# A change to a kernel

A Trainium2 kernel in raw Bass. Each change is traced through the code before it is run; then its result is given, and at the end why.

## The inputs

From the reference program:

~~~python
kernel_name = 'mk_decoder_preln_d2_seqx_r8_17c77f'
~~~

The reference program's inputs, by name, type and shape:

~~~text
x: float32 [32, 128, 128]
ctx_2048: float32 [32, 128, 256]
mask_BxS2_fk1: float32 [32, 128]
mask_BxS2_if0: int32 [32, 128]
L0_attn_w_qkv: float32 [8, 16, 48]
L0_attn_w_proj: float32 [8, 16, 16]
L0_attn_b_proj: float32 [128]
L0_xattn_W_src: float32 [256, 256]
L0_xattn_b_src: float32 [256]
L0_xattn_W_tgt: float32 [128, 128]
L0_xattn_b_tgt: float32 [128]
L0_xattn_W_out: float32 [128, 256]
L0_xattn_b_out: float32 [128]
L0_ffn_gate_W: float32 [128, 8]
L0_ffn_gate_b: float32 [8]
L0_ffn_W1: float32 [8, 128, 256]
L0_ffn_b1: float32 [8, 256]
L0_ffn_W2: float32 [8, 256, 128]
L0_ffn_b2: float32 [8, 128]
L0_ffn_ln_gamma: float32 [128]
L0_ffn_ln_beta: float32 [128]
L1_attn_W_in: float32 [548, 128]
L1_attn_conv_w: float32 [288, 4]
L1_attn_conv_b: float32 [288]
L1_attn_dt_bias: float32 [4]
L1_attn_A_log: float32 [4]
L1_attn_D: float32 [4]
L1_attn_norm_w: float32 [256]
L1_attn_W_out: float32 [128, 256]
L1_xattn_W_in: float32 [128, 128]
L1_xattn_b_in: float32 [128]
L1_xattn_g_res: float32 [128]
L1_xattn_g_init: float32 [256]
L1_ffn_U1: float32 [128, 32]
L1_ffn_V1: float32 [32, 512]
L1_ffn_b1: float32 [512]
L1_ffn_U2: float32 [512, 32]
L1_ffn_V2: float32 [32, 128]
L1_ffn_b2: float32 [128]
~~~

## The kernel

This version passes the check below. Parts that the changes do not touch are left out, as marked.

~~~python
from contextlib import ExitStack
import numpy as np
import concourse.bass as bass
from concourse import mybir
F32 = mybir.dt.float32
BF16 = mybir.dt.bfloat16
I32 = mybir.dt.int32
U32 = mybir.dt.uint32
ACT = mybir.ActivationFunctionType
ALU = mybir.AluOpType
AX = mybir.AxisListType
B, S, D, DC = 32, 128, 128, 256
G = 4
NG = B // G
GT = G * S
# ... lines 16 to 18 left out
E, HID = 8, 256
EC = HID // 128
DI, NS, HM, HP = 256, 16, 4, 64
TAPS = 4
# ... lines 23 to 36 stand in the diff
def places(cols):
    at, out = 0, {}
    for name, n in cols:
        out[name] = (at, at + n)
        at += n
    return out, at
# ... lines 43 to 52 stand in the diff
            return stack.enter_context(nc.sbuf_tensor(name, shape, dt))
        by_sem = []
        def sem(name, n=1):
            s = stack.enter_context(nc.semaphore(name))
            by_sem.append((s, n))
            return s
        def counter(g):
            def at(s, c):
                n = [k for t, k in by_sem if t is s][0]
                return g * n + c
            return at
        bank = [stack.enter_context(nc.psum_tensor(f"bank{i}", [128, 512], F32)) for i in range(8)]
        FB, BB = bank[0:4], bank[4:8]
        def seqs(b):
            return b[:, :].rearrange("p (b c) -> p b c", b=G)
        def cols(b):
            return slice(128 * b, 128 * b + 128)
# ... lines 70 to 76 stand in the diff
        tri = sb("tri", [128, 128])
        after = sb("after", [128, 128])
        tri_bf = sb("tri_bf", [128, 128], BF16)
        decay = sb("decay", [128, 128])
# ... lines 81 to 87 stand in the diff
        neg_a = sb("neg_a", [128, HM])
        gb = sb("gb", [128, 128])
        woutn = sb("woutn", [128, 2, 128])
        winn = sb("winn", [128, 128])
        def w(name, k=None, n=128):
            a, b = W_AT[name]
            return W[:, a:b] if k is None else W[:, a + k * n:a + (k + 1) * n]
        def wp(name, k=0):
            return WP[:, P_AT[name][0] + k:P_AT[name][0] + k + 1]
        def wr(name):
# ... lines 98 to 100 left out
        X = sb("X", [128, G, D])
# ... lines 102 to 115 left out
        PT = sb("PT", [128, 2, 4, 128])
        base = PT[:, 0, 0, :]
# ... lines 118 to 132 left out
        lsh = sb("lsh", [128, G, E])
        lex = sb("lex", [128, G, E])
# ... lines 135 to 140 stand in the diff
        OH = sb("OH", [128, G, 128], BF16)
        bnd = sb("bnd", [128, G, 128], BF16)
        csq = SM[:].rearrange("p a b c -> p (a b) c").rearrange("p (b k) c -> p b (k c)", k=2)
        css = sb("css", [128, G])
        cr = sb("cr", [128, G])
        XL = sb("XL", [128, G, D])
# ... lines 147 to 159 stand in the diff
        X3 = sb("X3", [128, G, D])
        xp = sb("xp", [128, 3, G, S + TAPS - 1])
        u = sb("u", [128, 3, G, S])
        th = sb("th", [128, 3, G, S])
        xs = sb("xs", [128, 2, G, S])
# ... lines 165 to 173 left out
        R = RE[:, 0:2, :].rearrange("p b (h t) -> p b h t", h=HM)
# ... lines 175 to 184 left out
        X4 = f1
        X4b = sb("X4b", [128, G, D])
        q6 = sb("q6", [128, G])
# ... lines 188 to 196 stand in the diff
        x_loaded, c_loaded, m_loaded, l_loaded, mt_loaded, stored = (
            sem(n, 16) for n in ("x_loaded", "c_loaded", "m_loaded", "l_loaded", "mt_loaded", "stored"))
        class Norms:
            def __init__(self, part, n):
# ... lines 201 to 208 left out
                self.xn_ready = sem(part + "_xn_ready", n)
                self.xt_psum = sem(part + "_xt_psum", 3)
                self.xt_ready = sem(part + "_xt_ready", 3)
        NF, NB = Norms("front", 3), Norms("back", 4)
# ... lines 213 to 222 left out
        neg_ready, bm_ready = sem("neg_ready"), sem("bm_ready")
        k1_psum, k1_ready, q1_psum, q1_ready = (sem(n, 2) for n in ("k1_psum", "k1_ready", "q1_psum", "q1_ready"))
# ... lines 225 to 241 stand in the diff
        conv_step, th_ready, bc_ready, xs_ready = sem("conv_step", 12), sem("th_ready", 3), sem("bc_ready", 2), sem("xs_ready", 2)
# ... lines 243 to 253 left out
        qf_psum, qf_ready, x6_psum, x6_ready = sem("qf_psum"), sem("qf_ready"), sem("x6_psum"), sem("x6_ready")
# ... lines 255 to 264 left out
        def run(engine, front, back):
# ... lines 266 to 268 left out
            alone(back(NG - 1), BACK_STAGES)
# ... lines 270 to 276 stand in the diff
                sp.dma_start(X[:], x_t[:, bass.ds(g * G, G), :]).then_inc(x_loaded, 16)
            def load_rest(g):
                sp.dma_start(C[:], c_t[:, bass.ds(g * G, G), :]).then_inc(c_loaded, 16)
                sp.dma_start(MT[:], m_t[:, bass.ds(g * G, G)]).then_inc(mt_loaded, 16)
                sp.dma_start(MB[:], mask[bass.ds(g * G, G), :].unsqueeze(0).broadcast_to([128, G, S])
                             ).then_inc(m_loaded, 16)
                sp.dma_start(LT[:], l_t[:, bass.ds(g * G, G)]).then_inc(l_loaded, 16)
            def load_next(g):
                at = counter(g)
                sp.wait_ge(NF.xn_ready, at(NF.xn_ready, 1))
# ... lines 287 to 303 left out
        def _(pool):
            pg = nc.gpsimd
            nconst = [0]
            def const(ins):
                nconst[0] += 1
                ins.then_inc(const_pool, 1)
                pool.wait_ge(const_pool, nconst[0])
# ... lines 311 to 314 left out
            for out_, step, sign, op in ((ident, 1, -1, ALU.is_equal), (tri, 1, -1, ALU.is_ge),
                                         (tri_bf, 1, -1, ALU.is_ge), (after, -1, 1, ALU.is_gt)):
                const(pg.affine_select(out=out_[:], in_=ones, pattern=[[step, 128]], compare_op=op,
                                       fill=0.0, base=0, channel_multiplier=sign))
            const(pg.iota(iota_row[:], pattern=[[1, 128]], base=0, channel_multiplier=0,
                          allow_small_or_imprecise_dtypes=True))
            const(pg.iota(iota_part1[:], pattern=[[0, 1]], base=1, channel_multiplier=1,
                          allow_small_or_imprecise_dtypes=True))
            const(pg.iota(base, pattern=[[1, 128]], base=0, channel_multiplier=-1,
                          allow_small_or_imprecise_dtypes=True))
            const(pg.tensor_scalar(base, base, 0.0, None, ALU.max))
            const(pg.memset(decay[:], float(-np.expm1(-PATCH_EPS))))
# ... lines 327 to 340 stand in the diff
                pool.wait_ge(N.ve_ready, at(N.ve_ready, k + 1))
                return pg.tensor_tensor(N.rstd[:], N.vs[:], halfneg[:, 0:G], ALU.pow)
            def front(g, first):
                at, prev = counter(g), counter(g - 1)
                pool.wait_ge(x_loaded, at(x_loaded, 16))
                pg.tensor_tensor(xb[:], X[:], over_g(wr("bproj")), ALU.add).then_inc(xb_ready, 1)
                inverse_std(at, NF, 0).then_inc(NF.rstd_ready, 1)
# ... lines 348 to 352 left out
                pg.tensor_tensor(cr[:], css[:], eps[:, 0:G], ALU.add).then_inc(cr_ready, 1)
                pool.wait_ge(cr_ready, at(cr_ready, 1))
                pg.tensor_tensor(cr[:], cr[:], halfneg[:, 0:G], ALU.pow).then_inc(cr_ready, 1)
# ... lines 356 to 358 left out
                pg.tensor_tensor(X1b[:], X1[:], over_g(wr("bout")), ALU.add).then_inc(xb_ready, 1)
                inverse_std(at, NF, 1).then_inc(NF.rstd_ready, 1)
# ... lines 361 to 363 left out
                if not first:
# ... lines 365 to 375 stand in the diff
                yield
                inverse_std(at, NB, 1).then_inc(NB.rstd_ready, 1)
                for _ in range(6):
                    yield
                pool.wait_ge(dA_ready, at(dA_ready, 1))
                for b in range(G):
                    if b >= 2:
                        pool.wait_ge(seg_psum, at(seg_psum, b - 1))
                    pg.tensor_tensor(R[:, b % 2, :, :], tri[:, :].unsqueeze(1).broadcast_to([128, HM, 128]),
                                     dA[:, b, :].unsqueeze(2).broadcast_to([128, HM, 128]),
                                     ALU.mult).then_inc(r_ready, 1)
# ... lines 387 to 406 left out
                pg.tensor_tensor(q6[:], NB.rstd[:], NB.rstd[:], ALU.mult).then_inc(r6_step, 1)
                pool.wait_ge(r6_step, at(r6_step, 2))
                pg.tensor_tensor(NB.vs[:], q6[:], NB.mv[:, :, 1], ALU.mult).then_inc(r6_step, 1)
                pool.wait_ge(r6_step, at(r6_step, 3))
                pg.tensor_tensor(q6[:], NB.vs[:], eps[:, 0:G], ALU.add).then_inc(r6_step, 1)
                pool.wait_ge(r6_step, at(r6_step, 4))
                pg.tensor_tensor(q6[:], q6[:], halfneg[:, 0:G], ALU.pow).then_inc(r6_step, 1)
                pool.wait_ge(r6_step, at(r6_step, 5))
                pg.tensor_tensor(NB.rstd[:], NB.rstd[:], q6[:], ALU.mult).then_inc(NB.rstd_ready, 1)
                for _ in range(4):
                    yield
# ... lines 418 to 430 stand in the diff
                def copy_xt(k, src, dst=XT):
                    act.wait_ge(NF.xt_psum, at(NF.xt_psum, k + 1))
                    ac.copy(dst[:], src[:, :]).then_inc(NF.xt_ready, 1)
                def exps(j0, n, scale):
                    for t in range(n + 3):
                        j = t - 2
                        if 0 <= j < n:
# ... lines 438 to 440 left out
                            ac.activation(PT[:, j % 2, :, :], FB[2][:, :], ACT.Exp, scale=scale).then_inc(pt_ready, 1)
# ... lines 442 to 461 left out
                ac.copy(AT[:], FB[2][:, :]).then_inc(at_ready, 1)
# ... lines 463 to 472 left out
                ac.copy(AT[:], FB[0][:, :]).then_inc(at_ready, 1)
                yield
# ... lines 475 to 482 stand in the diff
                ac.activation(lex[:], lsh[:], ACT.Exp).then_inc(lex_ready, 1)
# ... lines 484 to 489 left out
                if not first:
                    act.wait_ge(x5_psum, prev(x5_psum, 1))
                ac.copy(dp[:], seqs(FB[1])).then_inc(dp_ready, 1)
                yield
            def back(g):
                at = counter(g)
# ... lines 496 to 516 stand in the diff
                yield
# ... lines 518 to 521 left out
                ac.copy(xp[0:64, 2, :, TAPS - 1:], seqs(BB[2])[0:64]).then_inc(xp_ready, 1)
                yield
                for k in range(2):
                    act.wait_ge(xp_psum, at(xp_psum, k + 2))
                    ac.copy(xp[:, k, :, TAPS - 1:], seqs(BB[k])).then_inc(xp_ready, 1)
                act.wait_ge(dt_step, at(dt_step, 2))
                ac.activation(dte[:], dta[:], ACT.Exp).then_inc(dte_ready, 1)
# ... lines 529 to 572 left out
                for k in range(4):
                    act.wait_ge(hf_psum, at(hf_psum, k + 1))
                    ac.activation(HF[:, k, :], BB[k % 3][:, :], ACT.Gelu_apprx_tanh,
                                  bias=wp("bff1", k)).then_inc(hf_ready, 1)
# ... lines 577 to 580 left out
            run(act, front, back)
# ... lines 582 to 588 stand in the diff
            v.tensor_scalar(gb[:], wr("ginit"), float(np.exp(-PATCH_EPS)), None, ALU.mult).then_inc(const_vec, 1)
            dve.wait_ge(const_act, 1)
            v.tensor_scalar(neg_a[:], neg_a[:], -1.0, None, ALU.mult).then_inc(const_vec, 1)
            dve.wait_ge(const_vec, 5)
            dve.wait_ge(const_pool, N_CONST)
            carried = [0]
            def carry():
                k = carried[0] % 32
                carried[0] += 1
                v.memset(mark[:, k:k + 1], 0.0)
            def statistics(at, N, k, src):
                for b in range(G):
                    v.bn_stats(N.bst[:, b, :], src[:, b, :]).then_inc(N.bn_done, 1)
# ... lines 602 to 612 left out
            def front(g, first):
                at, prev = counter(g), counter(g - 1)
                links = [0]
                def link(ins):
                    links[0] += 1
                    ins.then_inc(link_sem, 1)
                    dve.wait_ge(link_sem, at(link_sem, links[0]))
# ... lines 620 to 630 left out
                def maxima(j0, n):
                    for t in range(n + 3):
                        if t < n:
# ... lines 634 to 637 left out
                            v.tensor_reduce(m, sc, AX.X, ALU.max).then_inc(max_ready, 1)
# ... lines 639 to 641 left out
                            v.tensor_tensor(SM[:, t % 2, :, :], sc, m.unsqueeze(2).broadcast_to([128, 4, 128]),
                                            ALU.subtract).then_inc(sm_ready, 1)
# ... lines 644 to 649 stand in the diff
                v.tensor_scalar(negrow[:], MB[:].rearrange("p b t -> p (b t)"), 0.0, -BIG, ALU.is_equal, ALU.mult
# ... lines 651 to 667 left out
                    v.scalar_tensor_tensor(KT[:, i, :], FB[i][:, :], wp("bk1", i),
                                           MB[:].rearrange("p b t -> p (b t)"), ALU.add, ALU.mult).then_inc(k1_ready, 1)
# ... lines 670 to 692 left out
                    v.scalar_tensor_tensor(QT[:, i, :], FB[i][:, :], wp("bq1", i),
                                           MB[:].rearrange("p b t -> p (b t)"), ALU.add, ALU.mult).then_inc(q1_ready, 1)
# ... lines 695 to 723 left out
                for r in range(2):
                    for b in range(G):
                        ins = v.tensor_scalar(oh[:, r, b, :], iota_row[:, 0:E], topf[:, b, r:r + 1], None, ALU.is_equal)
                ins.then_inc(oh_ready, 1)
# ... lines 728 to 740 stand in the diff
                link(v.tensor_tensor(lsh[:], lex[:], oh[:, 1, :, :], ALU.mult))
                link(v.tensor_reduce(l2[:], lsh[:], AX.X, ALU.add))
                link(v.tensor_tensor(gv[:, 1, :], l2[:], gv[:, 0, :], ALU.mult))
# ... lines 744 to 749 stand in the diff
                v.tensor_tensor(bi[:], bi[:], bw[:], ALU.add).then_inc(bi_step, 1)
# ... lines 751 to 764 left out
                if not first:
                    dve.wait_ge(x5_psum, prev(x5_psum, 1))
# ... lines 767 to 770 left out
                assert links[0] == LINKS, links
# ... lines 772 to 802 stand in the diff
                normed(at, NB, 0, f1, YN)
                dve.wait_ge(NB.xn_ready, at(NB.xn_ready, 1))
                v.tensor_tensor(f1[:], YN[:], over_g(wr("gamma")), ALU.mult).then_inc(gamma_done, 1)
                dve.wait_ge(gamma_done, at(gamma_done, 1))
                dve.wait_ge(xb_ready, at(xb_ready, 3))
                v.tensor_tensor(X3[:], f1[:], X2b[:], ALU.add).then_inc(x3_ready, 1)
# ... lines 809 to 815 left out
                def convolve(q, k):
# ... lines 817 to 819 left out
                    cw = P_AT["cw"][0] + TAPS * k
                    v.tensor_scalar(uk, xp[0:n, k, :, 0:S], WP[0:n, cw:cw + 1], wp("cb", k)[0:n], ALU.mult, ALU.add
                                    ).then_inc(conv_step, 1)
# ... lines 823 to 926 left out
                v.tensor_copy(Pt, BB[3][0:RANK, :]).then_inc(p_ready, 1)
# ... lines 928 to 931 left out
                v.tensor_copy(Qt, BB[3][0:RANK, :]).then_inc(qf_ready, 1)
# ... lines 933 to 936 left out
                v.tensor_tensor(X6[:], seqs(BB[3]), X5b[:], ALU.add).then_inc(x6_ready, 1)
                yield
            run(dve, front, back)
# ... lines 940 to 946 stand in the diff
                for b in range(G):
                    ins = nc.tensor.transpose(dst[:, cols(b)], src[:, b, :], ident[:])
                return ins
            def front(g, first):
                at, prev = counter(g), counter(g - 1)
                def attention(j0, n, width, values):
                    for t in range(n + 3):
                        if t < n:
                            i, q = t // 4, Q * (t % 4)
                            dst = FB[t % 2]
                            if t >= 2:
                                pe.wait_ge(sm_ready, at(sm_ready, j0 + t - 1))
                            if n == H1:
                                mm(dst[:, :], ones_bf[q:q + 1, :], negrow[q:q + 1, :], start=True, stop=False,
                                   skip_group_check=True)
# ... lines 962 to 1060 left out
                pe.wait_ge(NF.xn_ready, at(NF.xn_ready, 3))
                turn(FB[2], XL).then_inc(NF.xt_psum, 1)
                yield
                pe.wait_ge(NF.xt_ready, at(NF.xt_ready, 3))
                for b in range(G):
                    ins = mm(FB[0][:, E * b:E * b + E], XLT[:, cols(b)], w("gate"), start=True, stop=True)
# ... lines 1067 to 1076 stand in the diff
                yield
                pe.wait_ge(ohj_ready, at(ohj_ready, 1))
# ... lines 1079 to 1083 left out
                for b in range(G):
                    ins = mm(FB[2][:, cols(b)], bnd[:, b, :], tri_bf[:], start=True, stop=True)
# ... lines 1086 to 1134 stand in the diff
                yield
                pe.wait_ge(NB.xn_ready, at(NB.xn_ready, 2))
# ... lines 1137 to 1142 left out
                mm(BB[2][:, :], w("bc"), YNT[:], start=True, stop=True).then_inc(xp_psum, 1)
                yield
                for k in range(2):
                    mm(BB[k][:, :], w("xs", k), YNT[:], start=True, stop=True).then_inc(xp_psum, 1)
# ... lines 1147 to 1236 left out
def layout(i):
    f = np.float32
    Wt = np.zeros((128, W_N), f)
    Pc = np.zeros((128, P_N), f)
    def put(name, a, k=0):
        at = W_AT[name][0] + k
        Wt[:a.shape[0], at:at + a.shape[1]] = a
    def col(name, a, k=0):
        Pc[:a.shape[0], P_AT[name][0] + k] = a
# ... lines 1246 to 1251 left out
        at = 128 * (h // 4) + Q * (h % 4)
# ... lines 1253 to 1256 left out
    src, tgt = i["L0_xattn_W_src"].T, i["L0_xattn_W_tgt"].T
    for h in range(H1):
# ... lines 1259 to 1264 left out
        Pc[r:r + D1, P_AT["bq1"][0] + n] = i["L0_xattn_b_tgt"][mine]
    w_out = i["L0_xattn_W_out"].T
    for k in range(2):
# ... lines 1268 to 1278 stand in the diff
    put("bc", m_in[:, 2 * DI:2 * DI + NS], 0)
    put("bc", m_in[:, 2 * DI + NS:2 * DI + 2 * NS], 32)
    put("dt", m_in[:, 2 * DI + 2 * NS:])
    cw, cb = i["L1_attn_conv_w"], i["L1_attn_conv_b"]
    for k, (rows, at) in enumerate([(slice(0, 128), 0), (slice(128, 256), 0), (slice(256, 272), 0)]):
# ... lines 1284 to 1297 left out
    for k in range(4):
        put("u2", i["L1_ffn_U2"][128 * k:128 * k + 128], RANK * k)
        col("bff1", i["L1_ffn_b1"][128 * k:128 * k + 128], k)
    rows = [i["L0_attn_b_proj"], i["L0_xattn_b_src"][128:], i["L0_xattn_b_out"], i["L0_ffn_gate_b"],
# ... lines 1302 to 1314 stand in the diff
        a = np.ascontiguousarray(a)
# ... lines 1316 to 1321 left out
~~~

## The check

Each version is built for the chip and then run in the instruction-level simulator with its race detector on. The run must end, and the outputs must be finite and agree with the reference within bounds. A version can fail by a data race, a semaphore race, a deadlock, NaN or inf, wrong values, a read of memory that it has not written, or a refusal by the build. The simulator fills memory that was never written with NaN and refuses most reads of bytes that still belong to an earlier tile. The race detector takes semaphore waits and drains, with what follows from them, as order. Queue order serves between TensorE's matmuls and transposes, except in the row-tile case below; on another engine it does not order a compute instruction's write after an earlier compute instruction's read, whatever the distance. It also counts as data races, when nothing orders them, two engines on one PSUM bank and 32-partition quadrant, reads included; two matmuls from different row tiles of one tiling mode into one bank and quadrant; and two Pool instructions in which different Q7 cores both read or both write the same 16 partitions, the cores being counted from each operand's start partition. A wait on an engine's compute instruction covers its earlier compute instructions. Most reads of SBUF or PSUM bytes last written under another tensor's name are refused, padding included.

## Change 1, to the kernel above

~~~diff
--- before.py
+++ after.py
@@ -23,14 +23,20 @@
 FF, RANK = 512, 32
 LN_EPS = 1e-5
 PATCH_EPS = 1e-3
-N_CONST = 18
-FRONT_STAGES, BACK_STAGES = 57, 69
+N_CONST = 21
+FRONT_STAGES, BACK_STAGES = 57, 71
+SB = 128
+NBLK = GT // SB + E - 1
+RING = 4
+PIECES = [(0, 4), (4, 8), (8, NBLK)]
 BIG = 1e30
+T_W1, T_W2, T_B1, T_B2 = 0, HID, HID + EC * 128, HID + EC * 128 + EC
+T_N = T_B2 + 128
 W_COLS = [("q0", 4 * 128), ("k0", 4 * 128), ("v0", 128), ("proj", 128),
           ("k1", 2 * 2 * 128), ("v1", 2 * 128), ("q1", 2 * 128), ("out1", 2 * 128), ("gate", E),
-          ("w1", E * HID), ("w2", E * EC * 128), ("z", DI), ("xs", DI), ("bc", 128), ("dt", HM),
+          ("z", DI), ("xs", DI), ("bc", 128), ("dt", HM),
           ("mout", 2 * 128), ("win", 128), ("u1", RANK), ("u2", 4 * RANK)]
-P_COLS = [("bk1", 2), ("bq1", 2), ("b1", E * EC), ("cw", 3 * TAPS), ("cb", 3), ("bff1", 4),
+P_COLS = [("bk1", 2), ("bq1", 2), ("cw", 3 * TAPS), ("cb", 3), ("bff1", 4),
           ("normw", 2), ("gres", 1)]
 R_COLS = [("bproj", 128), ("bv1", 128), ("bout", 128), ("gateb", E), ("gamma", 128), ("beta", 128),
           ("dtb", HM), ("alog", HM), ("dskip", HM), ("bin", 128), ("ginit", 128), ("bff2", 128)]
@@ -43,10 +49,12 @@
 W_AT, W_N = places(W_COLS)
 P_AT, P_N = places(P_COLS)
 R_AT, R_N = places(R_COLS)
-def build(nc, x, ctx_in, mask, m_t, l_t, w_in, w_p, w_r, w_b2, w_v1, w_v2, out):
+def build(nc, x, ctx_in, mask, m_t, l_t, w_in, w_p, w_r, w_experts, w_v1, w_v2, out):
     x_t = x.rearrange("b t d -> t b d")
     c_t = ctx_in.rearrange("b t d -> t b d")
     o_t = out.rearrange("b t d -> t b d")
+    slots_x = nc.dram_tensor("slots_x", (NBLK * SB, D), F32).ap()
+    slots_y = nc.dram_tensor("slots_y", (NBLK * SB, D), F32).ap()
     stack = ExitStack()
     with stack:
         def sb(name, shape, dt=F32):
@@ -70,7 +78,6 @@
         W = sb("W", [128, W_N])
         WP = sb("WP", [128, P_N])
         WR = sb("WR", [128, R_N])
-        B2 = sb("B2", [E, 128])
         V1w = sb("V1w", [RANK, FF])
         V2w = sb("V2w", [RANK, 128])
         ident = sb("ident", [128, 128])
@@ -81,7 +88,10 @@
         ones_bf = sb("ones_bf", [128, 128], BF16)
         iota_row = sb("iota_row", [128, 128])
         iota_part1 = sb("iota_part1", [128, 1])
-        big_e = sb("big_e", [E, E, 128], BF16)
+        ones_f = sb("ones_f", [128, 128])
+        below = sb("below", [128, E, E])
+        filled = sb("filled", [128, GT // SB])
+        carry_at = sb("carry_at", [1, 32])
         halfneg = sb("halfneg", [128, 16])
         eps = sb("eps", [128, 16])
         mark = sb("mark", [1, 32])
@@ -135,6 +145,16 @@
         lsum = sb("lsum", [128, G])
         l2 = sb("l2", [128, G])
         oh = sb("oh", [128, 2, G, E])
+        ne = sb("ne", [128, 2, E])
+        full = sb("full", [128, 2, E, GT // SB])
+        nblk = sb("nblk", [128, 2, E])
+        endm = sb("endm", [128, 2, E, E])
+        endb = sb("endb", [128, 2, E])
+        start = sb("start", [128, 2, G, E])
+        at_e = sb("at_e", [128, 2, G, E])
+        slot = sb("slot", [128, 2, G])
+        le = sb("le", [128, 2, NBLK, E])
+        eb = sb("eb", [128, 2, NBLK])
         lf = sb("lf", [128, G])
         bi = sb("bi", [128, G])
         bw = sb("bw", [128, G])
@@ -147,13 +167,17 @@
         XLT = sb("XLT", [128, GT])
         X2b = sb("X2b", [128, G, D])
         gv = sb("gv", [128, 2, G])
-        ohT = sb("ohT", [E, 2, GT])
-        ohM = sb("ohM", [E, 2, GT], BF16)
+        pos = sb("pos", [128, 2, G], U32)
+        rows = sb("rows", [128, 2, NBLK], U32)
         sel = sb("sel", [128, G, 128])
         dp = sb("dp", [128, G, 128])
-        HS = sb("HS", [128, 3, GT])
-        boostT = sb("boostT", [128, GT])
-        eoT = sb("eoT", [128, GT])
+        wt = sb("wt", [128, RING, T_N])
+        xg = sb("xg", [128, NBLK, D])
+        xgT = sb("xgT", [128, NBLK, SB])
+        HS = sb("HS", [128, 3, EC, SB])
+        yo = sb("yo", [128, NBLK, D])
+        eo = sb("eo", [128, G, D])
+        boost = sb("boost", [128, G, D])
         f1 = sb("f1", [128, G, D])
         YN = sb("YN", [128, G, D])
         YNT = sb("YNT", [128, GT])
@@ -188,9 +212,10 @@
         X5 = X3
         X5b = X4b
         Pt = YNT[0:RANK, :]
-        Qt = boostT[0:RANK, :]
+        Qt = boost[0:RANK, :, :].rearrange("r b t -> r (b t)")
         X6 = sb("X6", [128, G, D])
         once = stack.enter_context(nc.semaphore("weights_loaded"))
+        slots_zeroed = stack.enter_context(nc.semaphore("slots_zeroed"))
         const_pool = stack.enter_context(nc.semaphore("pool_constants"))
         const_vec = stack.enter_context(nc.semaphore("vector_constants"))
         const_act = stack.enter_context(nc.semaphore("scalar_constants"))
@@ -225,17 +250,22 @@
         v1_psum, v1_part, v1_ready = sem("v1_psum"), sem("v1_part"), sem("v1_ready")
         gate_psum, lsh_ready, lex_ready, oh_ready = (
             sem(n) for n in ("gate_psum", "lsh_ready", "lex_ready", "oh_ready"))
-        oh_psum, ohm_ready = sem("oh_psum", 2), sem("ohm_ready", 2)
+        pos_ready, rows_ready = sem("pos_ready"), sem("rows_ready")
         lf_copied, bi_step, ohj_ready, cs_psum, nb_psum, bnd_ready, plug_psum, sel_ready = (
             sem(n, k) for n, k in (("lf_copied", 1), ("bi_step", 3), ("ohj_ready", 1), ("cs_psum", 1),
                                    ("nb_psum", 1), ("bnd_ready", 1), ("plug_psum", 1), ("sel_ready", 1)))
         css_ready, cr_ready, cu_ready, dp_psum, dp_ready = (
             sem(n, k) for n, k in (("css_ready", G), ("cr_ready", 2), ("cu_ready", 1), ("dp_psum", 1), ("dp_ready", 1)))
-        LINKS = 9
+        LINKS = 25
         link_sem = sem("gate_link", LINKS)
-        NH = 2 * E * EC
-        h_psum, h_act, h_vec, hs_used = sem("h_psum", NH), sem("h_act", NH // 2), sem("h_vec", NH // 2), sem("hs_used", NH)
-        eo_ready, boost_ready, et_psum, f_ready = sem("eo_ready", 2), sem("boost_ready"), sem("et_psum", 2), sem("f_ready", 2)
+        x_scattered, y_stored, eo_loaded = sem("x_scattered", 2 * G * 16), sem("y_stored", 2 * 3 * 16), sem("eo_loaded", 2 * G * 16)
+        xg_loaded = [sem(f"xg_loaded{k}", 2 * 16) for k in range(3)]
+        w_loaded = [sem(f"w_loaded{k}", 16 * len(range(k, 2 * NBLK, RING))) for k in range(RING)]
+        xg_psum, xg_ready = sem("xg_psum", 6), sem("xg_ready", 6)
+        NE, NO = 2 * ((NBLK + 1) // 2), 2 * (NBLK // 2)
+        h_psum, h_act, h_vec, y_psum, yo_ready = (
+            sem("h_psum", 2 * NBLK), sem("h_act", NE), sem("h_vec", NO), sem("y_psum", 2 * NBLK), sem("yo_ready", 2 * NBLK))
+        boost_ready, f_ready = sem("boost_ready"), sem("f_ready", 2)
         gamma_done, x3_ready = sem("gamma_done"), sem("x3_ready")
         z_psum, xp_psum, xp_ready, dt_psum = sem("z_psum", 2), sem("xp_psum", 3), sem("xp_ready", 3), sem("dt_psum")
         tz_ready, sz_ready = sem("tz_ready", 2), sem("sz_ready", 2)
@@ -270,7 +300,7 @@
         block = stack.enter_context(nc.Block())
         @block.sync
         def _(sp):
-            for dst, src in ((W, w_in), (WP, w_p), (WR, w_r), (B2, w_b2), (V1w, w_v1), (V2w, w_v2)):
+            for dst, src in ((W, w_in), (WP, w_p), (WR, w_r), (V1w, w_v1), (V2w, w_v2)):
                 sp.dma_start(dst[:], src).then_inc(once, 16)
             sp.sem_inc(stored, 1)
             def load_x(g):
@@ -327,14 +357,34 @@
             const(pg.tensor_tensor(base, decay[:], base, ALU.pow))
             const(pg.affine_select(out=decay[:], in_=base, pattern=[[1, 128]], compare_op=ALU.is_ge,
                                    fill=0.0, base=0, channel_multiplier=-1))
-            const(pg.memset(big_e[:], BIG))
-            const(pg.affine_select(out=big_e[:], in_=big_e[:], pattern=[[1, E], [0, 128]], compare_op=ALU.is_equal,
-                                   fill=0.0, base=0, channel_multiplier=-1))
+            const(pg.memset(ones_f[:], 1.0))
+            const(pg.memset(below[:], 1.0))
+            const(pg.affine_select(out=below[:], in_=below[:], pattern=[[1, E], [-1, E]], compare_op=ALU.is_ge,
+                                   fill=0.0, base=0, channel_multiplier=0))
+            const(pg.iota(filled[:], pattern=[[SB, GT // SB]], base=0, channel_multiplier=0,
+                          allow_small_or_imprecise_dtypes=True))
+            const(pg.memset(xg[:], 0.0))
+            pg.dma_start(slots_x.rearrange("(j p) d -> p j d", p=SB), xg[:]).then_inc(slots_zeroed, 16)
             pg.memset(V0[:], 1.0)
             pg.memset(V1[:], 1.0)
             const(pg.memset(xp[:], 0.0))
             assert nconst[0] == N_CONST
-            pool.wait_ge(once, 96)
+            pool.wait_ge(once, 80)
+            pool.wait_ge(slots_zeroed, 16)
+            carried = [0]
+            def carry():
+                k = carried[0] % 32
+                carried[0] += 1
+                pg.tensor_tensor(carry_at[:, k:k + 1], eps[0:1, 0:1], eps[0:1, 0:1], ALU.add)
+            def weights(at, m):
+                r, j = m // NBLK, m % NBLK
+                pg.indirect_dma_start(wt[:, m % RING, :], None, w_experts,
+                                      bass.IndirectOffsetOnAxis(ap=rows[:, r, j:j + 1], axis=0)
+                                      ).then_inc(w_loaded[m % RING], 16)
+            def scatter(r, src):
+                for b in range(G):
+                    pg.indirect_dma_start(slots_x, bass.IndirectOffsetOnAxis(ap=pos[:, r, b:b + 1], axis=0),
+                                          src[:, b, :], None).then_inc(x_scattered, 16)
             def inverse_std(at, N, k):
                 pool.wait_ge(N.mv_ready, at(N.mv_ready, G * (k + 1)))
                 pg.tensor_tensor(N.vs[:], N.mv[:, :, 1], eps[:, 0:G], ALU.add).then_inc(N.ve_ready, 1)
@@ -365,11 +415,56 @@
                     pool.wait_ge(x3_ready, prev(x3_ready, 1))
                 pg.tensor_tensor(X2b[:], X2[:], over_g(wr("beta")), ALU.add).then_inc(xb_ready, 1)
                 inverse_std(at, NF, 2).then_inc(NF.rstd_ready, 1)
-                for _ in range(FRONT_STAGES - 48):
+                for _ in range(6):
+                    yield
+                pool.wait_ge(NF.xn_ready, at(NF.xn_ready, 3))
+                carry()
+                pool.wait_ge(pos_ready, at(pos_ready, 1))
+                carry()
+                if not first:
+                    for k in range(3):
+                        pool.wait_ge(xg_loaded[k], prev(xg_loaded[k], 32))
+                        carry()
+                    pool.wait_ge(yo_ready, prev(yo_ready, 2 * NBLK))
+                    carry()
+                scatter(0, XL)
+                pool.wait_ge(rows_ready, at(rows_ready, 1))
+                carry()
+                for m in range(RING):
+                    weights(at, m)
+                for _ in range(FRONT_STAGES - 54):
                     yield
             def back(g):
                 at = counter(g)
-                for _ in range(39):
+                for r in range(2):
+                    for _ in range(6):
+                        yield
+                    for j in range(NBLK):
+                        m = r * NBLK + j + RING
+                        if m < 2 * NBLK:
+                            pool.wait_ge(yo_ready, at(yo_ready, m - RING + 1))
+                            carry()
+                            weights(at, m)
+                        if j < NBLK - 1:
+                            yield
+                    pool.wait_ge(y_stored, at(y_stored, 48 * (r + 1)))
+                    carry()
+                    if r == 1:
+                        pool.wait_ge(f_ready, at(f_ready, 1))
+                        carry()
+                    for b in range(G):
+                        pg.indirect_dma_start(eo[:, b, :], None, slots_y,
+                                              bass.IndirectOffsetOnAxis(ap=pos[:, r, b:b + 1], axis=0)
+                                              ).then_inc(eo_loaded, 16)
+                    yield
+                    yield
+                    if r == 0:
+                        pool.wait_ge(boost_ready, at(boost_ready, 1))
+                        carry()
+                        scatter(1, boost)
+                        yield
+                        yield
+                        yield
                     yield
                 inverse_std(at, NB, 0).then_inc(NB.rstd_ready, 1)
                 yield
@@ -418,13 +513,13 @@
                 pool.wait_ge(x5_ready, at(x5_ready, 1))
                 pg.tensor_tensor(X5b[:], X5[:], over_g(wr("bff2")), ALU.add).then_inc(xbb_ready, 1)
                 inverse_std(at, NB, 3).then_inc(NB.rstd_ready, 1)
-                for _ in range(BACK_STAGES - 61):
+                for _ in range(BACK_STAGES - 63):
                     yield
             run(pool, front, back)
         @block.scalar
         def _(act):
             ac = nc.scalar
-            act.wait_ge(once, 96)
+            act.wait_ge(once, 80)
             ac.activation(neg_a[:], wr("alog"), ACT.Exp).then_inc(const_act, 1)
             def front(g, first):
                 at, prev = counter(g), counter(g - 1)
@@ -475,8 +570,6 @@
                 yield
                 yield
                 yield
-                if not first:
-                    act.wait_ge(boost_ready, prev(boost_ready, 1))
                 copy_xt(2, FB[2], XLT)
                 yield
                 act.wait_ge(lsh_ready, at(lsh_ready, 1))
@@ -496,21 +589,47 @@
                 def copy_xt(k, src):
                     act.wait_ge(NB.xt_psum, at(NB.xt_psum, k + 1))
                     ac.copy(YNT[:], src[:, :]).then_inc(NB.xt_ready, 1)
+                def load_slots(r):
+                    act.wait_ge(x_scattered, at(x_scattered, G * 16 * (r + 1)))
+                    for k, (a, b) in enumerate(PIECES):
+                        act.dma_start(xg[:, a:b, :], slots_x[SB * a:SB * b, :].rearrange("(j p) d -> p j d", p=SB)
+                                      ).then_inc(xg_loaded[k], 16)
+                def store_slots(k):
+                    a, b = PIECES[k]
+                    act.wait_ge(yo_ready, at(yo_ready, r * NBLK + b))
+                    act.dma_start(slots_y[SB * a:SB * b, :].rearrange("(j p) d -> p j d", p=SB), yo[:, a:b, :]
+                                  ).then_inc(y_stored, 16)
+                load_slots(0)
                 for r in range(2):
-                    for n in range(E * EC + 2):
-                        m = r * E * EC + n
-                        if n < E * EC and n % 2 == 0:
+                    for k, (a, b) in enumerate(PIECES):
+                        act.wait_ge(xg_psum, at(xg_psum, 3 * r + k + 1))
+                        ac.copy(xgT[:, a:b, :].rearrange("d j s -> d (j s)"), BB[k][:, 0:SB * (b - a)]
+                                ).then_inc(xg_ready, 1)
+                        yield
+                    for t in range(NBLK + 2):
+                        m = r * NBLK + t
+                        if t < NBLK and t % 2 == 0:
                             act.wait_ge(h_psum, at(h_psum, m + 1))
                             if m >= 3:
-                                act.wait_ge(hs_used, at(hs_used, m - 2))
-                            ac.activation(HS[:, m % 3, :], BB[m % 2][:, :], ACT.Relu,
-                                          bias=wp("b1", n)).then_inc(h_act, 1)
-                        yield
-                    act.wait_ge(hs_used, at(hs_used, (r + 1) * E * EC))
-                    if r == 1:
-                        act.wait_ge(et_psum, at(et_psum, 1))
-                    ac.copy(eoT[:], BB[2][:, :]).then_inc(eo_ready, 1)
-                    yield
+                                act.wait_ge(y_psum, at(y_psum, m - 2))
+                            for c in range(EC):
+                                b1 = T_B1 + c
+                                ins = ac.activation(HS[:, m % 3, c, :], BB[t % 2][:, SB * c:SB * c + SB], ACT.Relu,
+                                                    bias=wt[:, m % RING, b1:b1 + 1])
+                            ins.then_inc(h_act, 1)
+                        for k, (a, b) in enumerate(PIECES[:2]):
+                            if t == b + 2:
+                                store_slots(k)
+                        yield
+                    store_slots(2)
+                    yield
+                    yield
+                    if r == 0:
+                        yield
+                        yield
+                        load_slots(1)
+                        yield
+                        yield
                 yield
                 yield
                 yield
@@ -582,7 +701,7 @@
         @block.vector
         def _(dve):
             v = nc.vector
-            dve.wait_ge(once, 96)
+            dve.wait_ge(once, 80)
             for k in range(2):
                 v.tensor_scalar(woutn[:, k, :], w("mout", k), wp("normw", k), None, ALU.mult).then_inc(const_vec, 1)
             v.tensor_scalar(winn[:], w("win"), wp("gres"), None, ALU.mult).then_inc(const_vec, 1)
@@ -644,6 +763,33 @@
                         if t == n // 2 + 2:
                             attended(0 if n == H0 else 2, 0, n // 2, D // n, j0 + n // 2)
                         yield
+                def slots(upto, total):
+                    dims = [128, 2, E, E]
+                    link(v.tensor_reduce(ne[:], total.rearrange("p r b e -> p r e b"), AX.X, ALU.add))
+                    link(v.tensor_tensor(full[:], ne[:].unsqueeze(3).broadcast_to([128, 2, E, GT // SB]),
+                                         filled[:].unsqueeze(1).unsqueeze(1).broadcast_to([128, 2, E, GT // SB]),
+                                         ALU.is_gt))
+                    link(v.tensor_reduce(nblk[:], full[:], AX.X, ALU.add))
+                    link(v.tensor_tensor(endm[:], nblk[:].unsqueeze(2).broadcast_to(dims),
+                                         below[:].unsqueeze(1).broadcast_to(dims), ALU.mult))
+                    link(v.tensor_reduce(endb[:], endm[:], AX.X, ALU.add))
+                    dims = [128, 2, NBLK, E]
+                    link(v.tensor_tensor(le[:], endb[:].unsqueeze(2).broadcast_to(dims),
+                                         iota_row[:, 0:NBLK].unsqueeze(1).unsqueeze(3).broadcast_to(dims), ALU.is_le))
+                    link(v.tensor_reduce(eb[:], le[:], AX.X, ALU.add))
+                    link(v.tensor_scalar(eb[:], eb[:], float(E - 1), 128.0, ALU.min, ALU.mult))
+                    if not first:
+                        dve.wait_ge(eo_loaded, prev(eo_loaded, 2 * G * 16))
+                    v.tensor_scalar(rows[:], eb[:], iota_part1[:, 0:1], 1.0, ALU.add, ALU.subtract
+                                    ).then_inc(rows_ready, 1)
+                    link(v.tensor_tensor(nblk[:], endb[:], nblk[:], ALU.subtract))
+                    link(v.tensor_scalar(start[:, :, 0, :], nblk[:], float(SB), -1.0, ALU.mult, ALU.add))
+                    for b in range(1, G):
+                        link(v.tensor_tensor(start[:, :, b, :], total[:, :, b - 1, :], start[:, :, b - 1, :], ALU.add))
+                    link(v.tensor_tensor(at_e[:], upto, start[:], ALU.add))
+                    link(v.tensor_tensor(at_e[:], at_e[:], oh[:], ALU.mult))
+                    link(v.tensor_reduce(slot[:], at_e[:], AX.X, ALU.add))
+                    v.tensor_copy(pos[:], slot[:]).then_inc(pos_ready, 1)
                 dve.wait_ge(x_loaded, at(x_loaded, 16))
                 statistics(at, NF, 0, X)
                 dve.wait_ge(m_loaded, at(m_loaded, 16))
@@ -728,13 +874,6 @@
                 dve.wait_ge(l_loaded, at(l_loaded, 16))
                 v.tensor_copy(lf[:], LT[:]).then_inc(lf_copied, 1)
                 yield
-                if not first:
-                    dve.wait_ge(hs_used, prev(hs_used, NH))
-                for r in range(2):
-                    dve.wait_ge(oh_psum, at(oh_psum, r + 1))
-                    ps = FB[[1, 3][r]][0:E, :]
-                    v.tensor_copy(ohT[:, r, :], ps)
-                    v.tensor_scalar(ohM[:, r, :], ps, 1.0, None, ALU.subtract).then_inc(ohm_ready, 1)
                 dve.wait_ge(lex_ready, at(lex_ready, 1))
                 link(v.tensor_reduce(lsum[:], lex[:], AX.X, ALU.add))
                 link(v.reciprocal(gv[:, 0, :], lsum[:]))
@@ -744,6 +883,8 @@
                 yield
                 dve.wait_ge(cs_psum, at(cs_psum, 1))
                 v.tensor_scalar(bi[:], FB[0][:, 0:G], 1.0, None, ALU.subtract).then_inc(bi_step, 1)
+                slots(FB[0][:, 64:128].rearrange("p (r b e) -> p r b e", r=2, b=G),
+                      FB[0][:, 128:192].rearrange("p (r b e) -> p r b e", r=2, b=G))
                 dve.wait_ge(bi_step, at(bi_step, 1))
                 v.tensor_scalar(bw[:], bi[:], 0.0, float(S), ALU.is_lt, ALU.mult).then_inc(bi_step, 1)
                 dve.wait_ge(bi_step, at(bi_step, 2))
@@ -772,31 +913,46 @@
             def back(g):
                 at = counter(g)
                 def weighted(r):
-                    dve.wait_ge(et_psum, at(et_psum, r + 1))
                     for b in range(G):
-                        ins = v.scalar_tensor_tensor(f1[:, b, :], BB[3][:, cols(b)], gv[:, r, b:b + 1],
+                        ins = v.scalar_tensor_tensor(f1[:, b, :], eo[:, b, :], gv[:, r, b:b + 1],
                                                      (XL if r == 0 else f1)[:, b, :], ALU.mult, ALU.add)
                     ins.then_inc(f_ready, 1)
                 for r in range(2):
-                    for n in range(E * EC + 2):
-                        m = r * E * EC + n
-                        if n < E * EC and n % 2:
+                    yield
+                    yield
+                    yield
+                    for t in range(NBLK + 2):
+                        m = r * NBLK + t
+                        if t < NBLK and t % 2:
                             dve.wait_ge(h_psum, at(h_psum, m + 1))
                             if m >= 3:
-                                dve.wait_ge(hs_used, at(hs_used, m - 2))
-                            v.tensor_scalar(HS[:, m % 3, :], BB[m % 2][:, :], wp("b1", n), 0.0, ALU.add, ALU.max
-                                            ).then_inc(h_vec, 1)
-                        if r == 1 and n == 3:
-                            weighted(0)
-                        yield
+                                dve.wait_ge(y_psum, at(y_psum, m - 2))
+                            for c in range(EC):
+                                b1 = T_B1 + c
+                                ins = v.tensor_scalar(HS[:, m % 3, c, :], BB[t % 2][:, SB * c:SB * c + SB],
+                                                      wt[:, m % RING, b1:b1 + 1], 0.0, ALU.add, ALU.max)
+                            ins.then_inc(h_vec, 1)
+                        if t >= 2:
+                            m -= 2
+                            dve.wait_ge(y_psum, at(y_psum, m + 1))
+                            if r == 1 and t == 2:
+                                dve.wait_ge(y_stored, at(y_stored, 48))
+                            v.tensor_tensor(yo[:, t - 2, :], BB[3 - t % 2][:, 0:D], wt[:, m % RING, T_B2:T_B2 + D],
+                                            ALU.add).then_inc(yo_ready, 1)
+                        yield
+                    yield
+                    yield
+                    dve.wait_ge(eo_loaded, at(eo_loaded, G * 16 * (r + 1)))
                     if r == 0:
-                        dve.wait_ge(hs_used, at(hs_used, E * EC))
-                        dve.wait_ge(eo_ready, at(eo_ready, 1))
-                        v.scalar_tensor_tensor(boostT[:], BB[2][:, :], 0.5, XLT[:], ALU.mult, ALU.add
-                                               ).then_inc(boost_ready, 1)
-                    yield
-                weighted(1)
-                yield
+                        v.scalar_tensor_tensor(boost[:], eo[:], 0.5, XL[:], ALU.mult, ALU.add).then_inc(boost_ready, 1)
+                        weighted(0)
+                        yield
+                        yield
+                        yield
+                        yield
+                    else:
+                        weighted(1)
+                        yield
                 dve.wait_ge(f_ready, at(f_ready, 2))
                 statistics(at, NB, 0, f1)
                 yield
@@ -940,7 +1096,7 @@
         @block.tensor
         def _(pe):
             mm = nc.tensor.matmul
-            pe.wait_ge(once, 96)
+            pe.wait_ge(once, 80)
             pe.wait_ge(const_vec, 5)
             pe.wait_ge(const_pool, N_CONST)
             def turn(dst, src):
@@ -1067,10 +1223,8 @@
                 ins.then_inc(gate_psum, 1)
                 yield
                 pe.wait_ge(oh_ready, at(oh_ready, 1))
-                for r in range(2):
-                    for b in range(G):
-                        ins = nc.tensor.transpose(FB[[1, 3][r]][0:E, cols(b)], oh[:, r, b, :], ident[:])
-                    ins.then_inc(oh_psum, 1)
+                mm(FB[0][:, 64:128], tri[:], oh[:].rearrange("t r b e -> t (r b e)"), start=True, stop=True)
+                mm(FB[0][:, 128:192], ones_f[:], oh[:].rearrange("t r b e -> t (r b e)"), start=True, stop=True)
                 pe.wait_ge(lf_copied, at(lf_copied, 1))
                 mm(FB[0][:, 0:G], tri[:], lf[:], start=True, stop=True).then_inc(cs_psum, 1)
                 yield
@@ -1086,49 +1240,50 @@
                 ins.then_inc(plug_psum, 1)
                 yield
                 pe.wait_ge(cu_ready, at(cu_ready, 1))
-                pe.wait_ge(ohm_ready, at(ohm_ready, 2))
                 mm(FB[1][:, :], decay[:], cu[:].rearrange("q b c -> q (b c)"), start=True, stop=True
                    ).then_inc(dp_psum, 1)
                 yield
             def back(g):
                 at = counter(g)
                 def relu_done(m):
-                    s = h_vec if m % 2 else h_act
-                    pe.wait_ge(s, at(s, m // 2 + 1))
-                pe.wait_ge(ohm_ready, at(ohm_ready, 2))
+                    r, j = m // NBLK, m % NBLK
+                    if j % 2:
+                        pe.wait_ge(h_vec, at(h_vec, r * NO // 2 + j // 2 + 1))
+                    else:
+                        pe.wait_ge(h_act, at(h_act, r * NE // 2 + j // 2 + 1))
                 for r in range(2):
-                    src = XLT if r == 0 else boostT
-                    acc = BB[2]
-                    for t in range(E * EC + 2):
-                        m = r * E * EC + t
-                        if t == 0:
-                            if r == 1:
-                                pe.wait_ge(boost_ready, at(boost_ready, 1))
-                            mm(acc[:, :], B2[:], ohT[:, r, :], start=True, stop=False, skip_group_check=True)
-                        if t < E * EC:
-                            if m >= 2:
+                    for k, (a, b) in enumerate(PIECES):
+                        pe.wait_ge(xg_loaded[k], at(xg_loaded[k], 16 * (r + 1)))
+                        for j in range(a, b):
+                            ins = nc.tensor.transpose(BB[k][:, cols(j - a)], xg[:, j, :], ident[:])
+                        ins.then_inc(xg_psum, 1)
+                        yield
+                    pe.wait_ge(xg_ready, at(xg_ready, 3 * r + 3))
+                    for t in range(NBLK + 2):
+                        m = r * NBLK + t
+                        if t < NBLK:
+                            pe.wait_ge(w_loaded[m % RING], at(w_loaded[m % RING], 16 * (m // RING + 1)))
+                            if t >= 2:
                                 relu_done(m - 2)
-                            mm(BB[m % 2][:, :], w("w1", t), src[:], start=True, stop=False, skip_group_check=True)
-                            mm(BB[m % 2][:, :], big_e[:, t // EC, :], ohM[:, r, :], start=False, stop=True,
-                               skip_group_check=True).then_inc(h_psum, 1)
+                            for c in range(EC):
+                                ins = mm(BB[t % 2][:, SB * c:SB * c + SB],
+                                         wt[:, m % RING, T_W1 + 128 * c:T_W1 + 128 * c + 128], xgT[:, t, :],
+                                         start=True, stop=True)
+                            ins.then_inc(h_psum, 1)
                         if t >= 2:
-                            n = t - 2
-                            relu_done(m - 2)
-                            mm(acc[:, :], w("w2", n), HS[:, (m - 2) % 3, :], start=False, stop=n == E * EC - 1,
-                               skip_group_check=True).then_inc(hs_used, 1)
-                        if r == 1 and t == 2:
-                            pe.wait_ge(eo_ready, at(eo_ready, 1))
-                            for b in range(G):
-                                ins = nc.tensor.transpose(BB[3][:, cols(b)], eoT[:, cols(b)], ident[:])
-                            ins.then_inc(et_psum, 1)
-                        yield
-                    yield
-                pe.wait_ge(eo_ready, at(eo_ready, 2))
-                pe.wait_ge(f_ready, at(f_ready, 1))
-                for b in range(G):
-                    ins = nc.tensor.transpose(BB[3][:, cols(b)], eoT[:, cols(b)], ident[:])
-                ins.then_inc(et_psum, 1)
-                yield
+                            m -= 2
+                            if t >= NBLK:
+                                relu_done(m)
+                            if t >= 4:
+                                pe.wait_ge(yo_ready, at(yo_ready, m - 1))
+                            for c in range(EC):
+                                ins = mm(BB[3 - t % 2][:, 0:D], HS[:, m % 3, c, :],
+                                         wt[:, m % RING, T_W2 + 128 * c:T_W2 + 128 * c + 128],
+                                         start=c == 0, stop=c == EC - 1)
+                            ins.then_inc(y_psum, 1)
+                        yield
+                    for _ in range(6 if r == 0 else 3):
+                        yield
                 yield
                 yield
                 yield
@@ -1268,11 +1423,11 @@
         put("v1", src[128 * k:128 * k + 128, 128:], 128 * k)
         put("out1", w_out[128 * k:128 * k + 128], 128 * k)
     put("gate", i["L0_ffn_gate_W"])
-    for e in range(E):
-        put("w1", i["L0_ffn_W1"][e], HID * e)
-        for c in range(EC):
-            put("w2", i["L0_ffn_W2"][e, 128 * c:128 * c + 128], 128 * (EC * e + c))
-            col("b1", i["L0_ffn_b1"][e, 128 * c:128 * c + 128], EC * e + c)
+    table = np.concatenate([
+        i["L0_ffn_W1"],
+        i["L0_ffn_W2"].reshape(E, EC, 128, 128).transpose(0, 2, 1, 3).reshape(E, 128, EC * 128),
+        i["L0_ffn_b1"].reshape(E, EC, 128).transpose(0, 2, 1),
+        np.broadcast_to(i["L0_ffn_b2"][:, None, :], (E, 128, 128))], axis=2).reshape(E * 128, T_N)
     m_in = i["L1_attn_W_in"].T
     put("z", m_in[:, 0:DI])
     put("xs", m_in[:, DI:2 * DI])
@@ -1302,13 +1457,13 @@
             i["L0_ffn_ln_gamma"], i["L0_ffn_ln_beta"], i["L1_attn_dt_bias"], i["L1_attn_A_log"], i["L1_attn_D"],
             i["L1_xattn_b_in"], i["L1_xattn_g_init"][:128], i["L1_ffn_b2"]]
     Rr = np.ascontiguousarray(np.broadcast_to(np.concatenate(rows), (128, R_N)))
-    return Wt, Pc, Rr, i["L0_ffn_b2"], i["L1_ffn_V1"], i["L1_ffn_V2"]
+    return Wt, Pc, Rr, table, i["L1_ffn_V1"], i["L1_ffn_V2"]
 def kernel(**inputs):
     import concourse.bacc as bacc
     from concourse.bass_utils import run_bass_kernel_spmd
     i = {k: np.asarray(a) for k, a in inputs.items()}
     arrays = [i["x"], i["ctx_2048"], i["mask_BxS2_fk1"], i["mask_BxS2_fk1"].T, i["mask_BxS2_if0"].T, *layout(i)]
-    names = ["x", "ctx", "mask", "mask_t", "lens_t", "w", "wp", "wr", "b2", "v1", "v2"]
+    names = ["x", "ctx", "mask", "mask_t", "lens_t", "w", "wp", "wr", "experts", "v1", "v2"]
     nc = bacc.Bacc("TRN2", target_bir_lowering=False, num_devices=1)
     feed, args = {}, []
     for name, a in zip(names, arrays):
~~~

### Trace

1. Diff, in order.
- Constants: N_CONST 21, BACK_STAGES 71, NBLK = 4+7 = 11, RING 4, PIECES (0,4),(4,8),(8,11), T_N = 642. `w1`, `w2`, `b1` and `B2` go.
- DRAM `slots_x`, `slots_y` (1408×128).
- SBUF: `ones_f`, `below`, `filled`, `carry_at`, the routing tiles `ne` to `eb`, `pos`/`rows` (U32), `wt`, `xg`, `xgT`, `HS`, `yo`, `eo`, `boost`. `Qt` now aliases `boost`.
- Semaphores: `x_scattered`, `xg_loaded`, `w_loaded`, `y_stored`, `eo_loaded`, `h_*`, `y_psum`, `yo_ready`. LINKS 25, `once` 80.
- Pool issues scatters, weight gathers and result gathers. ACT loads and stores slots, copies `xgT`, does even relus. DVE computes slots, odd relus, `yo`, `boost` and the weighted sums. PE uses BB[0..2] for transposes, BB[t%2] for h, BB[3-t%2] for y.
- `layout` builds the expert table.

2. Counts. Pool constants lose 2 and gain 5 (ones_f, two for below, filled, xg): 18+3 = 21, as asserted. Startup DMAs are 5×16 = 80. `slots` links: ne, full, nblk, endm, endb, le, eb, eb = 8; then nblk, start0, three starts, two at_e, slot = 8. 9+16 = 25 matches LINKS.

3. Stages. Experts in back: PE 3+13+6 = 22, then 3+13+3 = 19, so 41. DVE 22+19 = 41. Pool 6+10+2+3+1 = 22, then 6+10+2+1 = 19. ACT 22, then 18, formerly 38. Everything grows by 2, as BACK_STAGES does. Pool front: 6+3 = 9 = 57-48.

4. Do the routing values hold? `tri` gives the inclusive rank and `ones_f` the totals. `full` tests ne > 0,128,256,384, so nblk = ceil(ne/128); the sum is at most 11. `below` keeps f >= e, giving inclusive ends. Block j takes the count of ends <= j, capped at 7, times 128, plus (p+1) minus 1: the row 128e+p. start for b=0 is 128·(end-nblk)-1, later b add the previous totals, and `upto` is at least 1, so pos runs from 0 to 1407. Values are small integers, exact in fp32.

5. Table: W1 at 0..255, W2 chunks at 256..511 with hidden on partitions, b1 at 512..513, b2 broadcast at 514..641. h is `W1c.T @ xgT`, hidden × slot, so a per-partition b1 is right. y is `HS.T @ W2c`, slot × D, so the broadcast b2 is right. Widths agree: 642 columns, 256 columns of h in a bank.

6. Three matmuls with `start=True` share FB[0] at columns 64:128, 128:192 and 0:4. Each is a complete group; the Trainium skill's PSUM page says the first matmul flag clears bits over the bank and not data, so finished columns survive. `cs_psum` on the last covers the other two. DVE reads one PSUM operand per instruction. `slots` precedes the later `bi_step` increments.

7. Weight ring. m=0..3 are issued in front after `yo_ready` prev 22 and `rows_ready`. At r=0, j=0, m=4 waits `yo_ready` 1, made by DVE at stage 5; Pool is at stage 6 and PE needs it at stage 7. Middle: m=15 (r=1, j=0) waits 12. Last: m=21 waits 18, which is block 17 done. Slot 0 sees m=0,4,..,20: 6 increments of 16; slot 3 sees 5, as declared. Relu readers of `wt` precede the y matmul and so `yo_ready`. One load per slot semaphore is in flight, so no count mixes loads.

8. HS and h banks. HS[m%3] waits `y_psum` m-2, covering block m-3. BB[t%2] at t>=2 waits `relu_done(m-2)`; for r=1, h_act starts from 6 and h_vec from 5. y at t>=4 waits `yo_ready` m-1 = block m-2 read. t=0,1 follow `xg_ready`.

9. Slot memory. scatter(0) waits `xg_loaded` prev 32. scatter(1) waits `boost_ready`, itself behind eo, y_stored, yo, PE and xg. Loads wait `x_scattered` 64 and 128, full counts with several DMAs in flight, which the skill's DMA page requires. ACT has waited `xg_psum` before reloading `xg`. `yo` for r=1 waits `y_stored` 48; a next group is behind `eo_loaded` prev 128. Every one of the 11 `yo` blocks is stored, so gathers find written rows, and `slots_x` starts zeroed, so padding slots stay finite.

10. Other overwrites. `eo` r=1 waits `f_ready` 1. `rows` and `pos` wait `eo_loaded` prev 128, behind every weight load and scatter. XL's scatter read is behind DVE's `eo_loaded` r=0 wait. XLT lost its `boost_ready` wait, but only the front gate matmul reads it now and `xt_psum` covers that. `Qt` is written after `boost`'s scatter is done. `carry_at` reuses a column after 29 carries or more; Pool does 29 carries per group after the first (7 front, 22 back), and each span holds waits that depend on Pool's earlier work.

11. Removed waits: `oh_psum`, `ohm_ready`, `hs_used`. FB[1] for dp follows `cu_ready`; FB[3] is no longer used there. `hs_used` protected ohT/ohM, now gone; `gv` follows `f_ready` 2.

12. BB[3] at r=0, t=2: the last reader is DVE's X6 of the previous group. PE then knows only `h_act` from relu 0; `h_vec` comes at t=3. In merged stretches the next front's norm waits could supply DVE order. In the lone last back it must come from the last front stage (`cu_ready`) falling after X6 on DVE. The merge rule and the line raising `cu_ready` are left out, so this stays possible and unproved.

13. The four scatters of one call run unordered. Their rows are distinct by step 4, since each token has its own slot within r. The Trainium skill warns about indices repeated in one DMA. Whether the detector judges by actual rows is not shown.

14. Deadlock: Pool's `y_stored` wait at stage 16 meets ACT's `store_slots(2)` at 16; eo at 16 precedes DVE at 18; boost at 18 precedes scatter(1), then ACT's load at 20 and PE at 22. No cycle appears. Space: `wt` 10272, three 5632 tiles and smaller ones, against about 16.4 KiB of W, 3 KiB of HS and further tiles freed; the total cannot be formed.

15. Weighing: no certain fault found. The riskiest new access is the BB[3] write at t=2; its ordering line is not printed. Next are the concurrent scatters, closed by unique `pos`. The forecast is a pass, with a data race as the main alternative.

Verdict before the run: it passes the check (chance of passing: 62 in 100).

### Result

The version failed with a data race.

~~~text
PsumBankConflict: PSUM bank conflict (core 0): PE WRITE(bank7) and the earlier DVE READ(bank7) both use PSUM bank 7, partitions 0-31, and nothing orders them: the earlier instruction is DVE instruction #2600 and engine PE is only synchronized with DVE instructions through #2598.
Prior Instruction I-2645 : DVE TensorTensor wait:S[stored]>=R[DVE_tmp_2642] out=[dt.float32@X6_set:[[512, 128], [1, 512]]] in=[dt.float32@bank7_set:[[512, 128], [1, 512]], dt.float32@X4b_set:[[512, 128], [1, 512]]] op=AluOpType.add  update:S[x6_ready]++1
Current Instruction I-4511 :  PE Matmult out=[dt.float32@bank7_set:[[512, 128], [1, 128]]] in=[dt.float32@wt_set+256:[[2568, 128], [1, 128]], dt.float32@HS_set:[[768, 128], [1, 128]]] start_tensor_calc=True stop_tensor_calc=False tile_size=(128, 128) tile_position=(0, 0) 
~~~

## Trying a fix

Step 12 found this: PE's bank7 write is block 0's first `y` matmul into `BB[3]`, and DVE instruction #2600 is the earlier `X6` read, with PE synchronized only through #2598. Block 1's Vector relu follows `X6`, so waiting for it before that matmul supplies the order.

~~~diff
--- before.py
+++ after.py
@@ -1273,4 +1273,6 @@
                         if t >= 2:
                             m -= 2
+                            if m == 0:
+                                relu_done(1)
                             if t >= NBLK:
                                 relu_done(m)
~~~

`relu_done(1)` waits for `h_vec` at this group's first count, raised on DVE after the previous `X6`. Its input, `h_psum` count 2, leaves PE at t=1, so no cycle forms; t=3 already makes the same wait. `BB[2]` is covered by `xg_ready`. No count or space changes. Other reuse between consecutive back parts traces as ordered, though left-out lines could still hide a second fault. A pass is likely. Chance of passing: 84 in 100.

The patched version passed the check.

The run confirms that ordering block 0's `y` matmul behind block 1's Vector relu closes the race and leaves no other failure in the check; it was not run on a chip. The patch cures the fault. A wait on the previous group's `x6_ready` is another place to mend, untested.

## Why change 1 failed

Two engines on one PSUM bank and quadrant need a semaphore order, by the check's rule and the Trainium skill's PSUM page. Before the change, `BB[3]` was first written in `back` at r=1, t=2, after PE had waited on `boost_ready` and `h_vec`, both raised by DVE after `X6`. A chip is exposed too: an overlap raises `PSUM_COLLISION`, and the read mostly returns wrong data.

The trace in hindsight. Step 12 reached the exact pair and noted that PE "knows only `h_act` from relu 0; `h_vec` comes at t=3". It then supposed that the last front stage's `cu_ready` might follow X6, and step 15 turned that unproved order into a pass.

The printed code gave reason to rank it higher. X6 is DVE's last work in `back`, no printed PE wait in `back` up to t=2 names a later DVE increment, and the removed code entered `BB[3]` only after `boost_ready`. Step 11's list of removed waits left out PE's wait on `boost_ready`, and the step did not ask what had ordered the first `BB[3]` write. Step 8's "t=0,1 follow `xg_ready`" does not cover y's first use of `BB[3]`.

The concurrent scatters of step 13, named as the next risk, stand unchanged in the patched version, which passes. The recounted constants, links and stages hold. Step 14's "about 16.4 KiB of W" should be 16 KiB, since `w1` and `w2` held 4096 fp32 columns; nothing turned on it.

To carry over. When a change makes a PSUM bank's first write in a loop earlier, find the last accesses, reads and writes, that other engines made to the same bank and quadrants, the previous trip included, and name the wait that orders each before that write; if no wait ahead of the write covers one, directly or through another engine, count it as a race.
